# A change to a kernel

A Trainium2 kernel in Tile for eight cores. Each change is traced through the code before it is run; then its result is given, and at the end why.

## The inputs

From the reference program:

~~~python
kernel_name = 'mk_adaln_d1_jaxref_r8_0be8da'
~~~

The reference program's inputs, by name, type and shape, before any split over the cores:

~~~text
L0_attn_x: bfloat16 [8, 512, 128]
L0_attn_pre_norm_w: bfloat16 [128]
L0_attn_conv_w: bfloat16 [128, 1, 4]
L0_attn_conv_b: bfloat16 [128]
L0_attn_w_a: bfloat16 [128, 128]
L0_attn_w_i: bfloat16 [128, 128]
L0_attn_w_v: bfloat16 [128, 128]
L0_attn_out_proj_w: bfloat16 [128, 128]
L0_attn_decay_bias: bfloat16 [128]
L0_attn_ffn_norm_w: bfloat16 [128]
L0_attn_w_gate_up: bfloat16 [1024, 128]
L0_attn_w_down: bfloat16 [128, 512]
L0_ffn_gamma: bfloat16 [128]
L0_ffn_beta: bfloat16 [128]
L0_ffn_Wr: bfloat16 [128, 8]
L0_ffn_br: bfloat16 [8]
L0_ffn_W1: bfloat16 [8, 128, 512]
L0_ffn_b1: bfloat16 [8, 512]
L0_ffn_W2: bfloat16 [8, 512, 128]
L0_ffn_b2: bfloat16 [8, 128]
L0_c: bfloat16 [8, 128]
L0_wmod: bfloat16 [128, 768]
~~~

## The kernel

This version passes the check below.

~~~python
from contextlib import ExitStack
from concourse import mybir
from concourse.masks import make_identity
from concourse.replica_groups import PhysicalAddress, get_dma_mask_from_physical, logical_to_physical_core_id
F32 = mybir.dt.float32
BF = mybir.dt.bfloat16
ALU = mybir.AluOpType
ACT = mybir.ActivationFunctionType
AX = mybir.AxisListType
ET = mybir.EngineType
ALL = ("core_a", "core_b", "hbm")
LNEXP = "natural_log_exp_and_others"
def input_shard_spec():
    return {"L0_attn_x": (ALL, None, None), "L0_c": (ALL, None)}
def kernel(tc, ins, outs):
    nc = tc.nc
    pe, act, dve, pool, sp = nc.tensor, nc.scalar, nc.vector, nc.gpsimd, nc.sync
    out = outs[0]
    g = lambda k: ins[k][(slice(None),) * len(ins[k].shape)]
    with ExitStack() as es:
        sb = es.enter_context(tc.sbuf_pool(name="sb", bufs=1))
        ps = es.enter_context(tc.psum_pool(name="ps", bufs=1))
        def S(shape, dt, name):
            return sb.tile(shape, dt, name=name)
        def bank(tag, bufs, shape=(128, 512), dt=F32):
            return ps.tile(list(shape), dt, name=tag, tag=tag, bufs=bufs)
        V = lambda: bank("v", 1)
        W3 = lambda: bank("w", 3)
        turn = [0]
        def W():
            turn[0] += 1
            return W3() if turn[0] % 4 else V()
        TR = lambda: bank("tr", 1, (128, 512), BF)
        HV = lambda t_, h: t_[:, 256 * h:256 * h + 256]
        es.enter_context(tc.manual_schedule(engines={ET.PE, ET.Activation, ET.DVE, ET.Pool, ET.SP}))
        def load(t_, src, q=sp):
            q.dma_start(out=t_, in_=src)
        def col(k, q=sp):
            t_ = S([128, 1], BF, "c_" + k)
            src = g(k)
            load(t_[:], src.rearrange("a d -> d a") if len(src.shape) == 2 else src.rearrange("(d a) -> d a", a=1), q)
            return t_
        x_sb = S([128, 2, 2, 128], BF, "x_sb")
        xv = g("L0_attn_x")[0].rearrange("(h p j) d -> p h j d", p=128, j=2)
        load(x_sb[:, 0], xv[:, 0])
        load(x_sb[:, 1], xv[:, 1])
        act.preload_act_table_set(LNEXP)
        ident = S([128, 128], BF, "ident")
        make_identity(nc, ident[:])
        identf = S([128, 128], F32, "identf")
        pool.tensor_copy(identf[:], ident[:])
        wmod = S([128, 768], BF, "wmod")
        cw = S([128, 4], BF, "cw")
        wq = S([128, 3, 128], BF, "wq")
        cT = col("L0_c")
        load(wmod[:, 0:256], g("L0_wmod")[:, 0:256])
        load(wq[:, 1, :], g("L0_attn_w_a"), pool)
        load(wq[:, 0, :], g("L0_attn_w_v"))
        load(wq[:, 2, :], g("L0_attn_w_i"), pool)
        load(wmod[:, 256:768], g("L0_wmod")[:, 256:768])
        load(cw[:], g("L0_attn_conv_w").rearrange("d a k -> d (a k)"), pool)
        pnw = col("L0_attn_pre_norm_w", pool)
        cvb = col("L0_attn_conv_b")
        dcb = col("L0_attn_decay_bias")
        wo = S([128, 128], BF, "wo")
        load(wo[:], g("L0_attn_out_proj_w"))
        wgu = S([128, 2, 4, 128], BF, "wgu")
        load(wgu[:], g("L0_attn_w_gate_up").rearrange("(h p c) d -> p h c d", h=2, c=4))
        fnw = col("L0_attn_ffn_norm_w")
        wd = S([128, 128, 4], BF, "wd")
        load(wd[:], g("L0_attn_w_down").rearrange("d (p c) -> d p c", c=4))
        w1 = S([128, 8, 128, 4], BF, "w1")
        w2 = S([128, 8, 4, 128], BF, "w2")
        b1 = S([128, 8, 4], BF, "b1")
        def load_w2(lo, hi):
            load(w2[:, lo:hi], g("L0_ffn_W2")[lo:hi].rearrange("e (p c) h -> p e c h", c=4))
        def load_w1(lo, hi):
            load(w1[:, lo:hi], g("L0_ffn_W1")[lo:hi].rearrange("e d (p c) -> d e p c", c=4))
        load_w2(0, 2)
        load(b1[:], g("L0_ffn_b1").rearrange("e (p c) -> p e c", c=4))
        bet = col("L0_ffn_beta")
        load_w1(0, 4)
        load_w1(4, 8)
        load_w2(2, 4)
        load_w2(4, 8)
        gam = col("L0_ffn_gamma")
        wr = S([128, 8], BF, "wr")
        load(wr[:], g("L0_ffn_Wr"))
        b2 = S([8, 128], BF, "b2")
        load(b2[:], g("L0_ffn_b2"))
        br = S([128, 8], BF, "br")
        load(br[:], g("L0_ffn_br").rearrange("(a e) -> a e", a=1).to_broadcast([128, 8]))
        om = S([128, 128], BF, "om")
        dve.memset(om[:], 1.0 / 128)
        junk = S([128, 512], BF, "junk")
        dve.memset(junk[:], 0.0)
        eln = S([128, 1], F32, "eln")
        dve.memset(eln[:], 1e-5)
        erm = S([128, 1], F32, "erm")
        dve.memset(erm[:], 1e-6)
        hnT = S([128, 515], BF, "hnT")
        dve.memset(hnT[:, 0:3], 0.0)
        tmask = S([32, 4], F32, "tmask")
        ones1 = S([1, 128], BF, "ones1")
        dve.memset(ones1[:], 1.0)
        mhalf = S([128, 2], F32, "mhalf")
        pool.memset(mhalf[:], -0.5)
        onesc = S([128, 256], F32, "onesc")
        pool.memset(onesc[:], 1.0)
        dcb3 = S([128, 3], F32, "dcb3")
        pool.memset(dcb3[:], 0.0)
        rb1 = S([128, 8, 4], BF, "rb1")
        Cm = S([128, 128], BF, "Cm")
        pool.tensor_tensor(Cm[:], ident[:], om[:], op=ALU.subtract)
        pieces = [(0, 2), (2, 4)]
        every = [S([128, 8, 128 * (b - a)], BF, f"every{a}") for a, b in pieces]
        osb = lambda t: next(ev[:, 0, 128 * (t - a):128 * (t - a) + 128] for ev, (a, b) in zip(every, pieces) if a <= t < b)
        pool.memset(every[0][:, 1:8], 0.0)
        def warm(n, cols=256):
            t_ = bank("jk", 1)
            for _ in range(n):
                pe.matmul(t_[:, 0:cols], om[:], junk[:, 0:cols], start=True, stop=True)
        warm(12)
        xs = lambda h, j: x_sb[:, h, j, :]
        mv = S([128, 2, 2, 2], F32, "mv")
        st = S([128, 2, 2, 6], F32, "st")
        lnv = S([128, 2, 2], F32, "lnv")
        rs = S([128, 2, 2], F32, "rs")
        z = S([128, 2, 2, 128], F32, "z")
        ce_ = S([128, 1], F32, "ce_")
        sc_ = S([128, 1], BF, "sc_")
        mod = S([128, 6], F32, "mod")
        sa, ca, ga, sb_, cb, gb = [mod[:, i:i + 1] for i in range(6)]
        def stats(h):
            for j in range(2):
                dve.bn_stats(st[:, h, j, :], xs(h, j))
            for j in range(2):
                dve.bn_aggr(mv[:, h, j, :], st[:, h, j, :])
        def rstd(h):
            act.activation(lnv[:, h], mv[:, h, :, 1], ACT.Ln, bias=eln[:])
            act.activation(rs[:, h], lnv[:, h], ACT.Exp, scale=-0.5)
        hT = S([128, 512], F32, "hT")
        hb = S([128, 512], BF, "hb")
        sq = S([128, 2, 2, 128], BF, "sq")
        rr = S([128, 2, 2], F32, "rr")
        tj = lambda ap: ap.rearrange("d (p j) -> d j p", j=2)
        zps, m1 = [None, None], [None, None]
        def znorm(h, j):
            dve.tensor_scalar(z[:, h, j], xs(h, j), mv[:, h, j, 0:1], rs[:, h, j:j + 1], op0=ALU.subtract, op1=ALU.mult)
        def ztr(h):
            zps[h] = W()
            for j in range(2):
                pe.transpose(zps[h][:, j * 128:(j + 1) * 128], z[:, h, j], identf[:])
        def hmod(h):
            act.activation(sq[:, h].rearrange("d j p -> d (j p)"), zps[h][:, 0:256], ACT.Square, scale=ca, bias=sa)
            dve.tensor_scalar(tj(HV(hT, h)), zps[h][:, 0:256].rearrange("d (j p) -> d j p", j=2), ca, sa, op0=ALU.mult, op1=ALU.add)
        def rms1_stats(h):
            m1[h] = W()
            for j in range(2):
                pe.matmul(m1[h][:, j:j + 1], sq[:, h, j], om[:, 0:1], start=True, stop=True)
            act.activation(rr[:, h], m1[h][:, 0:2], ACT.Ln, bias=erm[:])
        def rms1_rows(h):
            for j in range(2):
                pe.matmul(tj(HV(m1[h], 1))[:, j], rr[:, h, j:j + 1].to_broadcast([128, 128]), identf[:], start=True, stop=True)
            dve.tensor_tensor(hnT[:, 3 + 256 * h:259 + 256 * h], HV(hT, h), HV(m1[h], 1), op=ALU.mult)
        for j in range(2):
            dve.bn_stats(st[:, 0, j, :], xs(0, j))
        for j in range(2):
            dve.bn_aggr(mv[:, 0, j, :], st[:, 0, j, :])
        act.activation(ce_[:], cT[:], ACT.Exp, scale=-1.0)
        rstd(0)
        dve.bn_stats(st[:, 1, 0, :], xs(1, 0))
        dve.bn_stats(st[:, 1, 1, :], xs(1, 1))
        dve.tensor_scalar(ce_[:], ce_[:], 1.0, None, op0=ALU.add)
        dve.bn_aggr(mv[:, 1, 0, :], st[:, 1, 0, :])
        dve.reciprocal(ce_[:], ce_[:])
        dve.bn_aggr(mv[:, 1, 1, :], st[:, 1, 1, :])
        rstd(1)
        dve.tensor_tensor(sc_[:], ce_[:], cT[:], op=ALU.mult)
        for h in range(2):
            for j in range(2):
                znorm(h, j)
        xT = S([128, 512], BF, "xT")
        xtp = ps.tile([128, 512], BF, name="xo", tag="xo", bufs=2)
        for h in range(2):
            for j in range(2):
                pe.transpose(xtp[:, 256 * h + 128 * j:256 * h + 128 * j + 128], xs(h, j), ident[:])
        mp = W()
        mpb = bank("xo", 2)
        def modcol(i, o):
            one = i in (1, 4)
            pe.matmul(o, wmod[:, 128 * i:128 * i + 128], sc_[:], start=True, stop=not one)
            if one:
                pe.matmul(o, ones1[:], ones1[:, 0:1], start=False, stop=True)
        wqp = TR()
        for j in range(3):
            pe.transpose(wqp[:, j * 128:(j + 1) * 128], wq[:, j, :], ident[:])
        for i in range(2):
            modcol(i, mp[:, i:i + 1])
        wqT = S([128, 3, 128], BF, "wqT")
        act.copy(wqT[:].rearrange("p a b -> p (a b)"), wqp[:, 0:384])
        act.copy(mod[:, 0:2], mp[:, 0:2])
        def xt_ev(h):
            act.copy(tj(HV(xT, h)), xtp[:, 256 * h:256 * h + 256].rearrange("d (j p) -> d j p", j=2))
        xt_ev(0)
        ztr(0)
        ztr(1)
        for i in range(2, 6):
            modcol(i, mpb[:, i:i + 1])
        scw = S([128, 4], F32, "scw")
        dve.tensor_tensor(scw[:], cw[:], pnw[:].to_broadcast([128, 4]), op=ALU.mult)
        wk = S([128, 4, 3, 128], BF, "wk")
        def taps(k):
            dve.tensor_scalar(wk[:, k].rearrange("p a b -> p (a b)"), wqT[:].rearrange("p a b -> p (a b)"), scw[:, k:k + 1], None, op0=ALU.mult)
        pool.tensor_copy(dcb3[:, 1:2], dcb[:])
        taps(0)
        taps(1)
        dve.tensor_copy(mod[:, 2:6], mpb[:, 2:6])
        hmod(0)
        hmod(1)
        warm(2)
        rms1_stats(0)
        bp = W()
        for j in range(3):
            pe.matmul(bp[:, j:j + 1], wqT[:, j, :], cvb[:], start=True, stop=True)
        act.activation(rr[:, 0], rr[:, 0], ACT.Exp, scale=-0.5)
        rms1_stats(1)
        act.activation(rr[:, 1], rr[:, 1], ACT.Exp, scale=-0.5)
        act.preload_act_table_set("sigmoid_and_others")
        taps(2)
        taps(3)
        bias = S([128, 3], F32, "bias")
        warm(2)
        rms1_rows(0)
        rms1_rows(1)
        dve.tensor_tensor(bias[:], bp[:, 0:3], dcb3[:], op=ALU.add)
        dve.reduce_sum(tmask[:], identf[0:32, 0:32].rearrange("p (t e) -> p t e", t=4), axis=AX.X)
        woT = S([128, 3, 128], BF, "woT")
        sgn = S([128, 2], F32, "sgn")
        m2 = mod[:, 2:6:3]
        pool.tensor_scalar(sgn[:], m2, 0.0, 2.0, op0=ALU.is_ge, op1=ALU.mult)
        pool.tensor_scalar(sgn[:], sgn[:], -1.0, None, op0=ALU.add)
        pool.tensor_tensor(m2, m2, sgn[:], op=ALU.mult)
        pool.tensor_scalar(m2, m2, 0.25, None, op0=ALU.max)
        pool.tensor_tensor(m2, m2, sgn[:], op=ALU.mult)
        gs = S([128, 2], BF, "gs")
        pool.tensor_copy(gs[:, 0:1], gb)
        pool.tensor_tensor(gs[:, 1:2], gb, sb_, op=ALU.mult)
        sbc = S([128, 1], BF, "sbc")
        pool.tensor_copy(sbc[:], sb_)
        Mcb = S([128, 128], BF, "Mcb")
        dga = S([128, 128], BF, "dga")
        dgaC = S([128, 128], BF, "dgaC")
        dve.tensor_scalar(dgaC[:], Cm[:], ga, None, op0=ALU.mult)
        dve.tensor_scalar(Mcb[:], Cm[:], cb, None, op0=ALU.mult)
        dve.tensor_scalar(dga[:], ident[:], ga, None, op0=ALU.mult)
        gc = S([128, 1], F32, "gc")
        pool.tensor_tensor(gc[:], gb, cb, op=ALU.mult)
        pool.memset(every[1][:, 1:8], 0.0)
        fnwf = S([128, 1], F32, "fnwf")
        gamf = S([128, 1], F32, "gamf")
        betB = S([128, 128], BF, "betB")
        b1f = S([128, 8, 4], F32, "b1f")
        csm = S([128, 1], BF, "csm")
        De = S([128, 1], F32, "De")
        csg = S([128, 1], F32, "csg")
        a = S([128, 512], F32, "a")
        ig = S([128, 512], F32, "ig")
        iv = S([128, 512], F32, "iv")
        a2 = S([128, 512], F32, "a2")
        def gate(h, j, q, c0=0):
            for k in range(4):
                pe.matmul(q[:, c0:c0 + 256], wk[:, k, j, :], hnT[:, k + 256 * h:k + 256 * h + 256], start=(k == 0), stop=(k == 3))
            return q
        qa0 = gate(0, 1, W())
        qa1 = gate(1, 1, W())
        qi0 = gate(0, 2, W())
        qi1 = gate(1, 2, W())
        gp = bank("xo", 2)
        for i in range(2):
            pe.matmul(gp[:, 128 * i:128 * i + 128], gs[:, i:i + 1].to_broadcast([128, 128]), ident[:], start=True, stop=True)
        pe.matmul(gp[:, 256:257], Cm[:], sbc[:], start=True, stop=True)
        qv = [gate(0, 0, bank("tr", 1)), gate(1, 0, bank("jk", 1))]
        wop = bank("xo", 2)
        pe.matmul(wop[:, 0:128], wo[:], ident[:], start=True, stop=True)
        pe.matmul(wop[:, 128:256], wo[:], dgaC[:], start=True, stop=True)
        pe.matmul(wop[:, 256:384], wo[:], dga[:], start=True, stop=True)
        gpa = S([128, 257], BF, "gpa")
        gbb, sgb = gpa[:, 0:128], gpa[:, 128:256]
        csb = S([128, 1], F32, "csb")
        act.activation(HV(a, 0), qa0[:, 0:256], ACT.Sigmoid, bias=bias[:, 1:2])
        xt_ev(1)
        act.activation(HV(a, 1), qa1[:, 0:256], ACT.Sigmoid, bias=bias[:, 1:2])
        act.activation(HV(ig, 0), qi0[:, 0:256], ACT.Sigmoid, bias=bias[:, 2:3])
        act.activation(HV(ig, 1), qi1[:, 0:256], ACT.Sigmoid, bias=bias[:, 2:3])
        act.preload_act_table_set("sqrt_and_others")
        ac = S([128, 512], F32, "ac")
        cd = S([128, 512], F32, "cd")
        w = S([128, 512], F32, "w_")
        s_ = S([128, 512], F32, "s_")
        rec = S([128, 512], BF, "rec")
        def decay(h):
            for n in range(4):
                if h == 0 and n % 2 == 0:
                    dve.tensor_scalar(HV(ac, n // 2), HV(a, n // 2), 1e-10, None, op0=ALU.max)
                c0 = 256 * h + 64 * n
                dve.tensor_tensor_scan(cd[:, c0:c0 + 64], ac[:, c0:c0 + 64], onesc[:, 0:64], 1e10, op0=ALU.mult, op1=ALU.mult)
        decay(0)
        decay(1)
        for h in range(2):
            pool.tensor_tensor(HV(a2, h), HV(a, h), HV(a, h), op=ALU.mult)
        pool.tensor_copy(fnwf[:], fnw[:])
        for h in range(2):
            pool.tensor_copy(HV(hb, h), HV(hT, h))
        pool.tensor_copy(betB[:], bet[:].to_broadcast([128, 128]))
        pool.tensor_scalar(rb1[:], b1[:], 0.0, None, op0=ALU.max)
        def ivm(h):
            dve.scalar_tensor_tensor(HV(iv, h), qv[h][:, 0:256], bias[:, 0:1], HV(ig, h), op0=ALU.add, op1=ALU.mult)
        def cdm(h):
            dve.scalar_tensor_tensor(HV(cd, h), HV(cd, h), 1.0, HV(iv, h), op0=ALU.min, op1=ALU.mult)
        ivm(0)
        ivm(1)
        cdm(0)
        cdm(1)
        wguT = S([128, 2, 4, 128], BF, "wguT")
        wdT = S([128, 4, 128], BF, "wdT")
        wdTc = S([128, 4, 128], BF, "wdTc")
        for h in range(2):
            act.activation(HV(w, h), HV(a2, h), ACT.Sqrt, scale=-1.0, bias=1.0)
        act.copy(woT[:].rearrange("p a b -> p (a b)"), wop[:, 0:384])
        act.copy(gpa[:], gp[:, 0:257])
        pool.tensor_copy(csb[:], gpa[:, 256:257])
        pool.tensor_scalar(csm[:], gpa[:, 256:257], 2.0 / 128, None, op0=ALU.mult)
        wgp = [ps.tile([128, 512], BF, name="w", tag="w", bufs=3), ps.tile([128, 512], BF, name="xo", tag="xo", bufs=2)]
        wdp = bank("tr", 1)
        def wgu_tr(hf):
            for c in range(4):
                pe.transpose(wgp[hf][:, c * 128:(c + 1) * 128], wgu[:, hf, c, :], ident[:])
        wgu_tr(0)
        b1ps = bank("jk", 1)
        b1v = b1ps[:, 0:32].rearrange("p (a b) -> p a b", a=8)
        pe.matmul(b1v, ident[:], b1[:], start=True, stop=False)
        def b1mm(es):
            for e in es:
                for c in range(4):
                    pe.matmul(b1v[:, e, c:c + 1], w1[:, e, :, c], bet[:], start=False, stop=False)
        b1mm(range(8))
        pe.matmul(b1ps[:, 0:32], ones1[:], junk[0:1, 0:32], start=False, stop=True)
        x1s = [W3(), W3()]
        m2 = V()
        xos = []
        for h in range(2):
            pe.matmul(x1s[h][:, 0:256], ident[:], HV(hb, h), start=True, stop=False)
        for c in range(4):
            pe.matmul(wdp[:, c * 128:(c + 1) * 128], wd[:, :, c], dgaC[:], start=True, stop=True)
        def warm2(n):
            for _ in range(n):
                pe.matmul(b1ps[:, 256:512], om[:], junk[:, 0:256], start=True, stop=True)
        def wgu_ev(h):
            act.activation(wguT[:, h].rearrange("p a b -> p (a b)"), wgp[h][:], ACT.Copy, scale=fnwf[:])
        wgu_ev(0)
        act.copy(b1f[:], b1v)
        for h in range(2):
            dve.scalar_tensor_tensor(HV(s_, h), HV(w, h), 1e-4, HV(cd, h), op0=ALU.max, op1=ALU.mult)
            dve.tensor_tensor_scan(HV(rec, h), HV(ac, h), HV(s_, h), rec[:, 255:256] if h else 0.0, op0=ALU.mult, op1=ALU.add)
        w2g = S([128, 8, 4, 128], BF, "w2g")
        def scale_w2(es):
            for e in es:
                pool.tensor_tensor(w2g[:, e], w2[:, e], gbb.unsqueeze(1).to_broadcast([128, 4, 128]), op=ALU.mult)
        scale_w2(range(2))
        sq2 = S([128, 512], BF, "sq2")
        hn2T = S([128, 512], BF, "hn2T")
        def xo_pre(h):
            xo = bank("xo", 2)
            xos.append(xo)
            pe.matmul(xo[:, 0:256], dgaC[:], HV(hb, h), start=True, stop=False)
            pe.matmul(xo[:, 0:256], Cm[:], HV(xT, h), start=False, stop=False)
            pe.matmul(xo[:, 0:256], woT[:, 1], HV(rec, h), start=False, stop=False)
        tk = lambda ap, h, j: tj(HV(ap, h))[:, j, :]
        bs = [None]
        def bs_mm(h, lhs, rhs, stop=False):
            for j in range(2):
                t = 2 * h + j
                pe.matmul(bs[0][:, t * 128:(t + 1) * 128], lhs(j), rhs(j), start=False, stop=stop)
        pe.matmul(x1s[0][:, 0:256], woT[:, 0], HV(rec, 0), start=False, stop=True)
        ces = [(e, c) for e in range(8) for c in range(4)]
        def cemm(n):
            for _ in range(n):
                e, c = ces.pop(0)
                pe.matmul(cp[:, e:e + 1], w2[:, e, c, :], rb1[:, e, c:c + 1], start=(c == 0), stop=(c == 3))
        rt = S([128, 4], F32, "rt")
        x1c = S([128, 512], F32, "x1c")
        def rms2_stats(h):
            for c in range(2):
                k = 256 * h + 128 * c
                pe.matmul(HV(m2, h)[:, c:c + 1], sq2[:, k:k + 128], om[:, 0:1], start=True, stop=True)
        def rms2_rows(h):
            for c in range(2):
                pe.matmul(HV(m2, h)[:, 128 * c:128 + 128 * c], rt[:, 2 * h + c:2 * h + c + 1].to_broadcast([128, 128]), identf[:], start=True, stop=True)
        def rms2_apply(h):
            dve.tensor_tensor(HV(hn2T, h), HV(x1c, h), HV(m2, h), op=ALU.mult)
        act.activation(HV(sq2, 0), x1s[0][:, 0:256], ACT.Square)
        wgu_tr(1)
        pe.matmul(b1ps[:, 40:41], csm[:].to_broadcast([128, 128]), gpa[:, 256:257], start=True, stop=True)
        warm2(2)
        rms2_stats(0)
        act.activation(rt[:, 0:2], m2[:, 0:2], ACT.Sqrt, bias=erm[:])
        warm2(1)
        pe.matmul(x1s[1][:, 0:256], woT[:, 0], HV(rec, 1), start=False, stop=True)
        xo_pre(0)
        act.activation(HV(sq2, 1), x1s[1][:, 0:256], ACT.Square)
        dve.tensor_copy(HV(x1c, 0), x1s[0][:, 0:256])
        dve.tensor_scalar(De[:], b1ps[:, 40:41], 0.5, 1e-5, op0=ALU.mult, op1=ALU.add)
        dve.reciprocal(rt[:, 0:2], rt[:, 0:2])
        rms2_rows(0)
        rms2_stats(1)
        dve.tensor_scalar(wguT[:, 1].rearrange("p a b -> p (a b)"), wgp[1][:], fnwf[:], None, op0=ALU.mult)
        dve.tensor_scalar(rt[:, 2:4], m2[:, 256:258], 1e-6, None, op0=ALU.add)
        pool.tensor_tensor(rt[:, 2:4], rt[:, 2:4], mhalf[:], op=ALU.pow)
        scale_w2(range(2, 3))
        act.preload_act_table_set("silu_and_others")
        wdp2 = bank("jk", 1)
        for c in range(4):
            pe.matmul(wdp2[:, c * 128:(c + 1) * 128], wd[:, :, c], dga[:], start=True, stop=True)
        xo_pre(1)
        act.copy(wdT[:].rearrange("p a b -> p (a b)"), wdp2[:])
        rms2_apply(0)
        dve.tensor_copy(HV(x1c, 1), x1s[1][:, 0:256])
        dve.tensor_copy(wdTc[:].rearrange("p a b -> p (a b)"), wdp[:])
        dgc = S([128, 128], BF, "dgc")
        av = S([128, 4, 512], BF, "av")
        sq3 = S([128, 512], BF, "sq3")
        sqg = S([128, 512], BF, "sqg")
        gB = S([128, 512], BF, "gB")
        hcb = S([128, 512], BF, "hcb")
        zb = S([128, 512], BF, "zb")
        zgg = S([128, 512], F32, "zgg")
        xnT = S([128, 512], BF, "xnT")
        cmp = S([128, 2, 6, 2], F32, "cmp")
        hc = xos
        def xo_down(h, cs):
            for c in cs:
                pe.matmul(xos[h][:, 0:256], wdTc[:, c, :], HV(av[:, c], h), start=False, stop=(c == 3))
        slp = S([128, 2, 256], F32, "slp")
        def glu(h, c):
            gp = V() if (h, c) == (1, 0) else W3()
            pe.matmul(gp[:, 0:256], wguT[:, 0, c, :], HV(hn2T, h), start=True, stop=True)
            pe.matmul(gp[:, 256:512], wguT[:, 1, c, :], HV(hn2T, h), start=True, stop=True)
            if (h, c) == (0, 0):
                act.activation(slp[:, 0], gp[:, 0:256], ACT.Silu)
                return gp
            if (h, c) == (1, 0):
                act.activation(slq[:, 0], gp[:, 0:256], ACT.Silu)
                act.copy(slq[:, 1], gp[:, 256:512])
                pool.tensor_tensor(HV(av[:, 0], 1), slq[:, 0], slq[:, 1], op=ALU.mult)
                return
            sl = sb.tile([128, 256], F32, name="sl", tag="sl", bufs=4)
            act.activation(sl[:], gp[:, 0:256], ACT.Silu)
            return lambda: dve.tensor_tensor(HV(av[:, c], h), sl[:], gp[:, 256:512], op=ALU.mult)
        slq = S([128, 2, 256], F32, "slq")
        cp = bank("tr", 1)
        lp = cp[:, 64:96]
        bs[0] = bank("jk", 1)
        bs_x = lambda h: bs_mm(h, lambda j: ident[:], lambda j: xs(h, j))
        bs_h = lambda h: bs_mm(h, lambda j: tk(hb, h, j), lambda j: dga[:])
        bs_r = lambda h: bs_mm(h, lambda j: tk(rec, h, j), lambda j: woT[:, 2])
        gp0 = glu(0, 0)
        av01 = glu(0, 1)
        act.copy(slp[:, 1], gp0[:, 256:512])
        pool.tensor_tensor(HV(av[:, 0], 0), slp[:, 0], slp[:, 1], op=ALU.mult)
        scale_w2(range(3, 4))
        rms2_rows(1)
        rms2_apply(1)
        av01()
        dve.tensor_scalar(dgc[:], ident[:], gc[:], None, op0=ALU.mult)
        glu(0, 2)()
        av03 = glu(0, 3)
        pe.matmul(bs[0][:].rearrange("p (a b) -> p a b", a=4), om[:], sgb.unsqueeze(1).to_broadcast([128, 4, 128]), start=True, stop=False)
        av03()
        glu(1, 0)
        av11 = glu(1, 1)
        xo_down(0, range(4))
        dve.tensor_copy(HV(hcb, 0), hc[0][:, 0:256])
        av11()
        glu(1, 2)()
        glu(1, 3)()
        bs_x(0)
        bs_x(1)
        pool.tensor_tensor(HV(sq3, 0), HV(hcb, 0), HV(hcb, 0), op=ALU.mult)
        pool.tensor_copy(gamf[:], gam[:])
        pool.tensor_tensor(csg[:], csb[:], gamf[:], op=ALU.mult)
        scale_w2(range(4, 8))
        gq = [None, None]
        def b2_g(h):
            gq[h] = W3() if h else V()
            pe.matmul(gq[h][:, 0:256], Mcb[:], HV(hcb, h), start=True, stop=True)
        def b2_stats(h):
            for i, (src, v) in enumerate(((sq3, om[:, 0:1]), (gB, csm[:]), (sqg, om[:, 0:1]))):
                for c in range(2):
                    k = 256 * h + 128 * c
                    pe.matmul(stb[:, 8 * h + 2 * i + c:8 * h + 2 * i + c + 1], src[:, k:k + 128], v, start=True, stop=True)
        def b2_rows(h, dst, k):
            for c in range(2):
                pe.matmul(dst[:, 128 * c:128 * c + 128], cmp[:, h, k, c:c + 1].to_broadcast([128, 128]), identf[:], start=True, stop=True)
        def b2_r3(h):
            act.activation(cmp[:, h, 1], stb[:, 8 * h:8 * h + 2], ACT.Ln, bias=eln[:])
            act.activation(cmp[:, h, 1], cmp[:, h, 1], ACT.Exp, scale=-0.5)
        def b2_v(h, mid=()):
            mid = iter(mid)
            fill = lambda: next(mid, lambda: None)()
            A, r3, pB, t, v, r4 = [cmp[:, h, i] for i in range(6)]
            s = stb[:, 8 * h:8 * h + 6]
            dve.tensor_scalar(A, s[:, 0:2], 1e-5, None, op0=ALU.add)
            fill()
            dve.reciprocal(pB, A)
            dve.tensor_tensor(t, r3, s[:, 2:4], op=ALU.mult)
            fill()
            dve.tensor_tensor(pB, pB, s[:, 4:6], op=ALU.mult)
            fill()
            dve.tensor_tensor(v, t, pB, op=ALU.add)
            for f in mid:
                f()
        def b2_r4(h):
            act.activation(cmp[:, h, 5], cmp[:, h, 4], ACT.Ln, bias=De[:])
            act.activation(cmp[:, h, 5], cmp[:, h, 5], ACT.Exp, scale=-0.5)
        def b2_zg(h):
            dve.scalar_tensor_tensor(HV(zgg, h), HV(gB, h), gamf[:], p3[h], op0=ALU.mult, op1=ALU.mult)
        def b2_z(h):
            dve.tensor_tensor(HV(zb, h), HV(hcb, h), p3[h], op=ALU.mult)
        def b2_xn(h, p4):
            dve.scalar_tensor_tensor(HV(xnT, h), HV(zgg, h), csg[:], p4[:, 0:256], op0=ALU.add, op1=ALU.mult)
        def bs_av(h, c0, c1):
            for c in range(c0, c1):
                bs_mm(h, lambda j: tk(av[:, c], h, j), lambda j: wdT[:, c, :])
        stb = W3()
        act.preload_act_table_set(LNEXP)
        brb = S([128, 8], F32, "brb")
        ce = S([128, 8], F32, "ce")
        cb2 = S([128, 8], F32, "cb2")
        tot = S([128, 1], F32, "tot")
        ddT = S([128, 4, 8], F32, "ddT")
        acc = S([128, 4, 128], F32, "acc")
        dd = S([32, 128], BF, "dd")
        ddd = S([32, 4, 128], BF, "ddd")
        b2_g(0)
        xo_down(1, range(3))
        bs_h(0)
        xo_down(1, (3,))
        dve.tensor_copy(HV(gB, 0), gq[0][:, 0:256])
        dve.tensor_tensor(HV(sqg, 0), HV(gB, 0), HV(gB, 0), op=ALU.mult)
        dve.tensor_copy(HV(hcb, 1), hc[1][:, 0:256])
        pe.matmul(cp[:, 48:56], betB[:], wr[:], start=True, stop=True)
        pe.matmul(cp[:, 8:16], b2[:], ident[0:8, 0:8], start=True, stop=True)
        cemm(12)
        b2_stats(0)
        bs_h(1)
        bs_r(0)
        b2_g(1)
        dve.tensor_tensor(HV(sq3, 1), HV(hcb, 1), HV(hcb, 1), op=ALU.mult)
        cemm(12)
        b2_r3(0)
        act.copy(HV(gB, 1), gq[1][:, 0:256])
        act.activation(HV(sqg, 1), gq[1][:, 0:256], ACT.Square)
        b2_v(0)
        b2_r4(0)
        p3 = [bank("xo", 2)[:, 0:256] for h in range(2)]
        b2_rows(0, p3[0], 1)
        dve.tensor_tensor(brb[:], cp[:, 48:56], br[:], op=ALU.add)
        b2_zg(0)
        b2_stats(1)
        b2_r3(1)
        bs_r(1)
        cemm(8)
        p4 = [W3(), V()]
        b2_rows(0, p4[0], 5)
        b2_rows(1, p3[1], 1)
        b2_v(1)
        b2_r4(1)
        b2_xn(0, p4[0])
        dve.tensor_scalar(ce[:], cp[:, 0:8], gb, None, op0=ALU.mult)
        b2_zg(1)
        dve.scalar_tensor_tensor(cb2[:], cp[:, 8:16], gb, ce[:], op0=ALU.mult, op1=ALU.add)
        b2_z(0)
        dve.reduce_sum(tot[:], cb2[:], axis=AX.X)
        dve.tensor_scalar(ddT[:], ce[:].unsqueeze(1).to_broadcast([128, 4, 8]), -1.0, tot[:], op0=ALU.mult, op1=ALU.add)
        bs_av(0, 0, 2)
        lg = S([128, 4, 8], F32, "lg")
        t8 = S([128, 4, 8], F32, "t8")
        G = S([128, 4, 8], F32, "G")
        mk = S([128, 4, 8], F32, "mk")
        sm = S([128, 4], F32, "sm")
        GT = S([32, 128], BF, "GT")
        bc = lambda ap: ap.to_broadcast([128, 4, 8])
        def logits(h):
            for j in range(2):
                t = 2 * h + j
                pe.matmul(lp[:, t * 8:t * 8 + 8], tk(xnT, h, j), wr[:], start=True, stop=True)
        def router(k):
            if k == 0:
                dve.tensor_tensor(lg[:], lp.rearrange("p (a b) -> p a b", a=4), brb[:].unsqueeze(1).to_broadcast([128, 4, 8]), op=ALU.add)
                for t in range(4):
                    dve.max(t8[:, t], lg[:, t])
            elif k == 1:
                dve.tensor_tensor(mk[:], lg[:], bc(t8[:, :, 1:2]), op=ALU.is_ge)
                dve.tensor_tensor(lg[:], lg[:], bc(t8[:, :, 0:1]), op=ALU.subtract)
            elif k == 2:
                act.activation(G[:], lg[:], ACT.Exp)
            elif k == 3:
                dve.reduce_sum(sm[:], G[:], axis=AX.X)
                dve.reciprocal(sm[:], sm[:])
                dve.tensor_tensor(G[:], G[:], mk[:], op=ALU.mult)
                dve.tensor_tensor(G[:], G[:], bc(sm[:].unsqueeze(2)), op=ALU.mult)
        h1s = {}
        def cols(hs):
            return (0, 512) if len(hs) == 2 else (256 * hs[0], 256 * hs[0] + 256)
        def up_(e, hs, on_dve=(2,), cs=range(4), alloc=W):
            lo, hi = cols(hs)
            h1 = h1s[e] if e in h1s else sb.tile([128, 4, 512], BF, name="h1", tag="h1", bufs=4)
            for c in cs:
                q = alloc()
                pe.matmul(q[:, 0:hi - lo], w1[:, e, :, c], xnT[:, lo:hi], start=True, stop=True)
                if c in on_dve:
                    dve.tensor_scalar(h1[:, c, lo:hi], q[:, 0:hi - lo], b1f[:, e, c:c + 1], 0.0, op0=ALU.add, op1=ALU.max)
                else:
                    act.activation(h1[:, c, lo:hi], q[:, 0:hi - lo], ACT.Relu, bias=b1f[:, e, c:c + 1])
            h1s[e] = h1
        ys = {}
        def dn(e, ts, tag=None):
            h1 = h1s[e]
            for t in ts:
                ys[e, t] = bank(tag, {"xo": 2, "w": 3}.get(tag, 1)) if tag else ys[e, t - 1]
                y = ys[e, t]
                for c in range(4):
                    pe.matmul(y[:, t * 128:(t + 1) * 128], tk(h1[:, c], t // 2, t % 2), w2g[:, e, c, :],
                              start=(c == 0), stop=(c == 3))
        def gating(e, ts):
            if True:
                for t in ts:
                    y = ys[e, t]
                    dve.scalar_tensor_tensor(osb(t) if e == 7 else acc[:, t], y[:, t * 128:(t + 1) * 128], G[:, t, e:e + 1],
                                             acc[:, t], op0=ALU.mult, op1=ALU.add)
        H0, H1, HB = (0,), (1,), (0, 1)
        def gtr():
            gtp = cp[0:32, 256:384]
            pe.transpose(gtp, G[:].rearrange("p t e -> p (t e)"), identf[:])
            act.copy(GT[:], gtp)
        A, B = (0, 1), (2, 3)
        def up(e, cs, on_dve=()):
            up_(e, HB, on_dve, cs)
        up_(0, H0, (), (0, 2), W3)
        b2_rows(1, p4[1], 5)
        b2_xn(1, p4[1])
        up_(0, H0, (), (1, 3), W3)
        turn[0] = 3
        logits(0)
        bs_av(0, 2, 3)
        logits(1)
        router(0)
        up_(0, H1, (1,))
        pe.transpose(cp[0:32, 128:256], ddT[:].rearrange("p t e -> p (t e)"), identf[:])
        router(1)
        b2_z(1)
        router(2)
        act.copy(dd[:], cp[0:32, 128:256])
        pool.tensor_tensor(ddd[:], dd[:].unsqueeze(1).to_broadcast([32, 4, 128]), tmask[:].unsqueeze(2).to_broadcast([32, 4, 128]), op=ALU.mult)
        bs_av(0, 3, 4)
        up(1, (0,))
        dn(0, (0,), "xo")
        router(3)
        up(1, (1,))
        bs_av(1, 0, 4)
        dn(0, (1,))
        gtr()
        up(1, (2,), (2,))
        for h in range(2):
            bs_mm(h, lambda j: tk(zb, h, j), lambda j: dgc[:])
        dn(0, (2,))
        up(1, (3,))
        pe.matmul(bs[0][:], GT[:], ddd[:].rearrange("p a b -> p (a b)"), start=False, stop=True)
        act.copy(acc[:].rearrange("p a b -> p (a b)"), bs[0][:])
        dn(0, (3,))
        up(2, (0,))
        T01, T23 = (0, 1), (2, 3)
        todo = [(0, T01), (0, T23)]
        u_ = [(e, c) for e in range(2, 8) for c in range(4)][1:]
        first = {(1, 0): "xo", (2, 0): "jk", (3, 0): "xo", (4, 0): "xo", (4, 2): "tr"}
        d_ = [(e, t, first.get((e, t)), ()) for e in range(1, 5) for t in range(4)]
        d_ = [(e, t, b, {3: (T01, T23)}.get(t, ()) if e < 4 else {1: (T01,), 3: (T23,)}.get(t, ())) for e, t, b, _ in d_]
        for e, b in ((5, "jk"), (6, "xo"), (7, "xo")):
            d_ += [(e, 0, b, ()), (e, 1, None, (T01,))]
        for e, b in ((5, "tr"), (6, "w"), (7, "w")):
            d_ += [(e, 2, b, ()), (e, 3, None, (T23,))]
        def down_step():
            e, t, b, ready = d_.pop(0)
            dn(e, (t,), b)
            todo.extend((e, ts) for ts in ready)
        def gate_step():
            if todo:
                gating(*todo.pop(0))
        k = 0
        while u_:
            for step in "UUDUD":
                if step == "U" and u_:
                    e, c = u_.pop(0)
                    k += 1
                    up(e, (c,), (c,) if k % 4 == 1 else ())
                    gate_step()
                elif step == "D":
                    down_step()
        while d_:
            down_step()
            gate_step()
        while todo:
            gate_step()
        with tc.collective(replica_groups=[list(range(8))], shared_outs=[ev[:, 1:8] for ev in every], sems=len(pieces)) as cc:
            for arm in tc.SwitchCoreId([ET.Pool], n=128):
                rank = arm.logical % 8
                first = arm.logical - rank
                pa = [PhysicalAddress.from_phys(logical_to_physical_core_id(first + k)) for k in range(8)]
                mask = [get_dma_mask_from_physical(pa[k].phys, pa[0].phys) if k else 0 for k in range(8)]
                for sem, ev in zip(cc.sems, every):
                    if rank:
                        cc.remote_dma(ev[:, rank], ev[:, 0], remote_sem=sem, pid=pa[0].pnc, routing_id=pa[0].rid, dma_engine_mask=mask[rank])
                    else:
                        cc.wait_entry_barrier(synchronizes=[ev[:, 1:8]])
                        cc.wait_inc(sem, sum(m.bit_count() for m in mask), acquire=[ev[:, 1:8]])
        for (a, b), ev in zip(pieces, every):
            for r0, r1 in ((0, 1), (1, 8)):
                sp.dma_start(out=out[r0:r1].rearrange("b (h p j) d -> p b h (j d)", h=2, j=2)[:, :, a // 2], in_=ev[:, r0:r1, :])
~~~

## The check

Each version is built for the chip and then run in the instruction-level simulator with its race detector on. The run must end, and the outputs must be finite and agree with the reference within bounds. A version can fail by a data race, a semaphore race, a deadlock, NaN or inf, wrong values, a read of memory that it has not written, or a refusal by the build. The simulator fills memory that was never written with NaN and refuses most reads of bytes that still belong to an earlier tile. Tile gives a tile its slot at its first write; tiles of one tag take their slots in the order in which the code first writes them, while other ready work may be reordered; a deadlock over slots is found when the kernel is built. The race detector takes semaphore waits and drains, with what follows from them, as order. Queue order serves between TensorE's matmuls and transposes, except in the row-tile case below; on another engine it does not order a compute instruction's write after an earlier compute instruction's read, whatever the distance. It also counts as data races, when nothing orders them, two engines on one PSUM bank and 32-partition quadrant, reads included; two matmuls from different row tiles of one tiling mode into one bank and quadrant; and two Pool instructions in which different Q7 cores both read or both write the same 16 partitions, the cores being counted from each operand's start partition. A wait on an engine's compute instruction covers its earlier compute instructions. Most reads of SBUF or PSUM bytes last written under another tensor's name are refused, padding included.

## Change 1, to the kernel above

~~~diff
--- before.py
+++ after.py
@@ -4,6 +4,7 @@
 from concourse.replica_groups import PhysicalAddress, get_dma_mask_from_physical, logical_to_physical_core_id
 F32 = mybir.dt.float32
 BF = mybir.dt.bfloat16
+FR = mybir.dt.float32r
 ALU = mybir.AluOpType
 ACT = mybir.ActivationFunctionType
 AX = mybir.AxisListType
@@ -49,6 +50,7 @@
         make_identity(nc, ident[:])
         identf = S([128, 128], F32, "identf")
         pool.tensor_copy(identf[:], ident[:])
+        identr = S([128, 128], FR, "identr")
         wmod = S([128, 768], BF, "wmod")
         cw = S([128, 4], BF, "cw")
         wq = S([128, 3, 128], BF, "wq")
@@ -105,6 +107,7 @@
         dve.memset(ones1[:], 1.0)
         mhalf = S([128, 2], F32, "mhalf")
         pool.memset(mhalf[:], -0.5)
+        pool.tensor_copy(identr[:], ident[:])
         onesc = S([128, 256], F32, "onesc")
         pool.memset(onesc[:], 1.0)
         dcb3 = S([128, 3], F32, "dcb3")
@@ -142,7 +145,8 @@
         hT = S([128, 512], F32, "hT")
         hb = S([128, 512], BF, "hb")
         sq = S([128, 2, 2, 128], BF, "sq")
-        rr = S([128, 2, 2], F32, "rr")
+        rr = S([128, 2, 2], FR, "rr")
+        rl = S([128, 2, 2], F32, "rl")
         tj = lambda ap: ap.rearrange("d (p j) -> d j p", j=2)
         zps, m1 = [None, None], [None, None]
         def znorm(h, j):
@@ -158,10 +162,10 @@
             m1[h] = W()
             for j in range(2):
                 pe.matmul(m1[h][:, j:j + 1], sq[:, h, j], om[:, 0:1], start=True, stop=True)
-            act.activation(rr[:, h], m1[h][:, 0:2], ACT.Ln, bias=erm[:])
+            act.activation(rl[:, h], m1[h][:, 0:2], ACT.Ln, bias=erm[:])
         def rms1_rows(h):
             for j in range(2):
-                pe.matmul(tj(HV(m1[h], 1))[:, j], rr[:, h, j:j + 1].to_broadcast([128, 128]), identf[:], start=True, stop=True)
+                pe.matmul(tj(HV(m1[h], 1))[:, j], rr[:, h, j:j + 1].to_broadcast([128, 128]), identr[:], start=True, stop=True)
             dve.tensor_tensor(hnT[:, 3 + 256 * h:259 + 256 * h], HV(hT, h), HV(m1[h], 1), op=ALU.mult)
         for j in range(2):
             dve.bn_stats(st[:, 0, j, :], xs(0, j))
@@ -223,9 +227,9 @@
         bp = W()
         for j in range(3):
             pe.matmul(bp[:, j:j + 1], wqT[:, j, :], cvb[:], start=True, stop=True)
-        act.activation(rr[:, 0], rr[:, 0], ACT.Exp, scale=-0.5)
+        act.activation(rr[:, 0], rl[:, 0], ACT.Exp, scale=-0.5)
         rms1_stats(1)
-        act.activation(rr[:, 1], rr[:, 1], ACT.Exp, scale=-0.5)
+        act.activation(rr[:, 1], rl[:, 1], ACT.Exp, scale=-0.5)
         act.preload_act_table_set("sigmoid_and_others")
         taps(2)
         taps(3)
@@ -388,7 +392,8 @@
             for _ in range(n):
                 e, c = ces.pop(0)
                 pe.matmul(cp[:, e:e + 1], w2[:, e, c, :], rb1[:, e, c:c + 1], start=(c == 0), stop=(c == 3))
-        rt = S([128, 4], F32, "rt")
+        rt = S([128, 4], FR, "rt")
+        rv = S([128, 4], F32, "rv")
         x1c = S([128, 512], F32, "x1c")
         def rms2_stats(h):
             for c in range(2):
@@ -396,7 +401,7 @@
                 pe.matmul(HV(m2, h)[:, c:c + 1], sq2[:, k:k + 128], om[:, 0:1], start=True, stop=True)
         def rms2_rows(h):
             for c in range(2):
-                pe.matmul(HV(m2, h)[:, 128 * c:128 + 128 * c], rt[:, 2 * h + c:2 * h + c + 1].to_broadcast([128, 128]), identf[:], start=True, stop=True)
+                pe.matmul(HV(m2, h)[:, 128 * c:128 + 128 * c], rt[:, 2 * h + c:2 * h + c + 1].to_broadcast([128, 128]), identr[:], start=True, stop=True)
         def rms2_apply(h):
             dve.tensor_tensor(HV(hn2T, h), HV(x1c, h), HV(m2, h), op=ALU.mult)
         act.activation(HV(sq2, 0), x1s[0][:, 0:256], ACT.Square)
@@ -404,19 +409,19 @@
         pe.matmul(b1ps[:, 40:41], csm[:].to_broadcast([128, 128]), gpa[:, 256:257], start=True, stop=True)
         warm2(2)
         rms2_stats(0)
-        act.activation(rt[:, 0:2], m2[:, 0:2], ACT.Sqrt, bias=erm[:])
+        act.activation(rv[:, 0:2], m2[:, 0:2], ACT.Sqrt, bias=erm[:])
         warm2(1)
         pe.matmul(x1s[1][:, 0:256], woT[:, 0], HV(rec, 1), start=False, stop=True)
         xo_pre(0)
         act.activation(HV(sq2, 1), x1s[1][:, 0:256], ACT.Square)
         dve.tensor_copy(HV(x1c, 0), x1s[0][:, 0:256])
         dve.tensor_scalar(De[:], b1ps[:, 40:41], 0.5, 1e-5, op0=ALU.mult, op1=ALU.add)
-        dve.reciprocal(rt[:, 0:2], rt[:, 0:2])
+        dve.reciprocal(rt[:, 0:2], rv[:, 0:2])
         rms2_rows(0)
         rms2_stats(1)
         dve.tensor_scalar(wguT[:, 1].rearrange("p a b -> p (a b)"), wgp[1][:], fnwf[:], None, op0=ALU.mult)
-        dve.tensor_scalar(rt[:, 2:4], m2[:, 256:258], 1e-6, None, op0=ALU.add)
-        pool.tensor_tensor(rt[:, 2:4], rt[:, 2:4], mhalf[:], op=ALU.pow)
+        dve.tensor_scalar(rv[:, 2:4], m2[:, 256:258], 1e-6, None, op0=ALU.add)
+        pool.tensor_tensor(rt[:, 2:4], rv[:, 2:4], mhalf[:], op=ALU.pow)
         scale_w2(range(2, 3))
         act.preload_act_table_set("silu_and_others")
         wdp2 = bank("jk", 1)
@@ -437,6 +442,7 @@
         zgg = S([128, 512], F32, "zgg")
         xnT = S([128, 512], BF, "xnT")
         cmp = S([128, 2, 6, 2], F32, "cmp")
+        rc = S([128, 2, 2, 2], FR, "rc")
         hc = xos
         def xo_down(h, cs):
             for c in cs:
@@ -501,14 +507,15 @@
                     pe.matmul(stb[:, 8 * h + 2 * i + c:8 * h + 2 * i + c + 1], src[:, k:k + 128], v, start=True, stop=True)
         def b2_rows(h, dst, k):
             for c in range(2):
-                pe.matmul(dst[:, 128 * c:128 * c + 128], cmp[:, h, k, c:c + 1].to_broadcast([128, 128]), identf[:], start=True, stop=True)
+                pe.matmul(dst[:, 128 * c:128 * c + 128], rc[:, h, k // 4, c:c + 1].to_broadcast([128, 128]), identr[:], start=True, stop=True)
         def b2_r3(h):
             act.activation(cmp[:, h, 1], stb[:, 8 * h:8 * h + 2], ACT.Ln, bias=eln[:])
-            act.activation(cmp[:, h, 1], cmp[:, h, 1], ACT.Exp, scale=-0.5)
+            act.activation(rc[:, h, 0], cmp[:, h, 1], ACT.Exp, scale=-0.5)
         def b2_v(h, mid=()):
             mid = iter(mid)
             fill = lambda: next(mid, lambda: None)()
             A, r3, pB, t, v, r4 = [cmp[:, h, i] for i in range(6)]
+            r3 = rc[:, h, 0]
             s = stb[:, 8 * h:8 * h + 6]
             dve.tensor_scalar(A, s[:, 0:2], 1e-5, None, op0=ALU.add)
             fill()
@@ -522,7 +529,7 @@
                 f()
         def b2_r4(h):
             act.activation(cmp[:, h, 5], cmp[:, h, 4], ACT.Ln, bias=De[:])
-            act.activation(cmp[:, h, 5], cmp[:, h, 5], ACT.Exp, scale=-0.5)
+            act.activation(rc[:, h, 1], cmp[:, h, 5], ACT.Exp, scale=-0.5)
         def b2_zg(h):
             dve.scalar_tensor_tensor(HV(zgg, h), HV(gB, h), gamf[:], p3[h], op0=ALU.mult, op1=ALU.mult)
         def b2_z(h):
~~~

### Trace

1. The hunks, in order.
- `FR = mybir.dt.float32r` adds a dtype name.
- `identr`, [128,128] FR in `sb`, is created. It is filled by `pool.tensor_copy(identr[:], ident[:])` after the `mhalf` memset.
- `rr` becomes FR and `rl` [128,2,2] F32 is added. The Ln in `rms1_stats` now writes `rl`, and the Exp reads `rl` and writes `rr`.
- `rms1_rows` uses `identr` as moving operand. Its output is still the `m1[h]` bank, columns 256 to 511, step 2.
- `rt` becomes FR and `rv` [128,4] F32 is added. Sqrt and the 1e-6 add write `rv`; reciprocal and the Pool pow write `rt`. `rms2_rows` uses `identr`.
- `rc` [128,2,2,2] FR is added. The Exp in `b2_r3` writes `rc[:, h, 0]` and the Exp in `b2_r4` writes `rc[:, h, 1]`. `b2_rows` reads `rc[:, h, k // 4]`, and `b2_v` rebinds `r3`.
- No semaphore, PSUM tag or bank count changes.

2. `identr`: who writes it before its first read? `make_identity(nc, ident[:])` fills `ident`, then the Pool copy writes all 128 by 128 elements of `identr`. The first reader is `rms1_rows(0)`, which comes far later in the text. It is a named tile, so Tile records the read after write and places the wait from Pool to PE. The values are 0 and 1, exact in BF and in any rounded fp32. `ident` starts at partition 0, so each Q7 core reads and writes its own 16 partitions. The copy after `pool.memset(mhalf[:], -0.5)` touches different bytes, and `onesc` after it does too. The read of `ident` is on the engine and cores that made it, with Tile holding the dependency; `pool.tensor_copy(identf[:], ident[:])` has the same shape. Closed.

3. `rr` and `rl` by hand.
- h=0: `rms1_stats(0)` writes `m1[0][:, 0:2]` by two matmuls. Ln with `erm` writes `rl[:, 0]`, two elements.
- Then `act.activation(rr[:, 0], rl[:, 0], ACT.Exp, scale=-0.5)` writes `rr[:, 0]`, two elements.
- h=1: the same for `rl[:, 1]` and `rr[:, 1]`.
- `rms1_rows(0)` reads `rr[:, 0, 0:1]` and `rr[:, 0, 1:2]`; `rms1_rows(1)` reads `rr[:, 1, ...]`. All four elements are written under the name `rr`.

Does any old reader or writer of `rr` remain? The names occur only in `rms1_stats`, the two Exp lines and `rms1_rows`, and all are converted. Splitting the in-place operation also removes a write after write on ACT, of Ln and Exp into `rr`. Closed.

4. Is the float32r matmul legal? Both operands are FR: `rr[...].to_broadcast([128, 128])` stationary and `identr[:]` moving, so no matmul mixes FR with F32. The output is an F32 PSUM tile. K=128, M=128 and N=128 keep the output within one 2 KiB bank. The language description says an explicit weight load is not for fp32 or fp32r, because matmul loads those itself, and only `pe.matmul` is used. The Trainium skill on PSUM names float32r matmuls as an existing kind that forces col_grp to 0xf. With 128 output partitions all four quadrants are written anyway, so the cleared region is the same.

5. Is the strided output of `rms1_rows` a fault? `tj(HV(m1[h], 1))[:, j]` is columns 256+j, 258+j, ..., 510+j: 128 elements of 4 bytes, step 2.
- j=0 clears the bank's bits and writes the even columns.
- j=1 clears bits again and writes the odd columns. Data is kept, and nothing accumulates.

Each address is a multiple of 4, so element alignment holds. The Trainium skill's PSUM page says non-contiguous patterns slow matmuls. It does not state a float32r rule on output step or on an even start, so a build rule there stays possible but unshown. Rows for `rms2_rows` and `b2_rows` have unit step, 128 wide. This remains the residual risk.

6. Stationary step 0: the broadcast element is one 4-byte FR word per partition, start offset 4·(2h+j) bytes, aligned to its size. The contraction gives out[m, n] = sum over p of rr[p]·identr[p, n] = rr[n], as before. Closed on value.

7. `rt` and `rv`.
- ACT Sqrt writes `rv[:, 0:2]` from `m2[:, 0:2]`; `dve.reciprocal(rt[:, 0:2], rv[:, 0:2])` follows; `rms2_rows(0)` reads `rt[:, 0:1]` and `rt[:, 1:2]`.
- Then `rms2_stats(1)` gives `m2[:, 256:258]`, DVE writes `rv[:, 2:4]`, and Pool writes `rt[:, 2:4]` with `mhalf` and pow. `rms2_rows(1)` reads 2:3 and 3:4.

Does Pool touch PSUM? Its operands are `rv`, `mhalf` and `rt`, all in SBUF. The output is FR where it was F32, which is 4 bytes wide; the arithmetic is an fp32 path with a rounded store. Columns 0:2 are read by PE while Pool writes 2:4 of the same tile: disjoint bytes. Closed, apart from whether the builder accepts FR as a Pool output, for which no printed line gives a refusal.

8. `rc` indices. `b2_rows(0, p3[0], 1)`: k // 4 = 0, written by `b2_r3(0)`. `b2_rows(0, p4[0], 5)`: k // 4 = 1, written by `b2_r4(0)`. `b2_rows(1, p3[1], 1)` gives `rc[:, 1, 0]` after `b2_r3(1)`, and `b2_rows(1, p4[1], 5)` gives `rc[:, 1, 1]` after `b2_r4(1)`. No k other than 1 and 5 is used. All slots are written before their reads.

9. `b2_v`: could `r3` still name the old slot? `r3 = rc[:, h, 0]` rebinds it before `dve.tensor_tensor(t, r3, s[:, 2:4], op=ALU.mult)`. `cmp[:, h, 1]` would hold the logarithm, but nothing else reads it. The multiply has an FR input from SBUF and an F32 input from PSUM. That is one PSUM tensor input, within the VectorE limit. `r4` is unpacked and not used. `b2_v(0)` follows `b2_r3(0)` in text, and `b2_v(1)` follows `b2_r3(1)`. Closed.

10. Precision. The FR stores round the reciprocal standard deviations. The results scale `hT`, `x1c`, `zgg` and `hcb`, and land in BF `hnT`, `hn2T`, `xnT` and `zb`, whose 8-bit significand is coarser. The Trainium skill does not give the width of float32r. A router tie within that distance could flip, but BF `xnT` already sets a larger noise. `gating` and the softmax keep F32, and `gtr` still uses `identf` with an F32 `G`. The remaining uses of `identf` (`ztr`, `tmask`, the `ddT` transpose) are with F32 partners. The accumulator check for low precision has no new reduction: each FR output is an elementwise store.

11. Order and hangs. The engine of every replaced instruction is unchanged. One Pool copy is added early, depending only on `ident`. No new slot sharing appears, as each added tile has its own name. `b2_rows` writes the same `p3` and `p4` banks as before, so the bank accesses of PE against DVE and ACT keep their Tile dependencies. Closed.

12. Weighing. No unwritten read, wrong index, new unordered access or mixed FR/F32 matmul turned up. The riskiest new access is the float32r matmul into the step-2 columns of `m1[h]`. The line `tj(HV(m1[h], 1))[:, j]` gives 128 aligned fp32 words in one bank and meets the stated rules, but an unstated build rule for float32r outputs would refuse it. The forecast is a pass, with refusal by the build as the main alternative.

Verdict before the run: it passes the check (chance of passing: 62 in 100).

### Result

The version was refused by the build.

~~~text
ValueError: Not accumulating in float32! This might be a precision bug. Fix or silence `with nc.allow_low_precision(reason=...):`
~~~

## Trying a fix

The message names no line, only an output not kept in float32. No reduction of this kernel has an FR output: the three `reduce_sum` calls write F32 tiles. FR outputs come from copies, Exp, the Pool `pow` and `dve.reciprocal(rt[:, 0:2], rv[:, 0:2])`. Copies, activations and `tensor_tensor` write BF elsewhere in the kernel that passes, but every `reciprocal` there writes F32 (`ce_`, `rt`, `pB`, `sm`). So the likely cause is that the builder asks F32 of a reciprocal's output, and `rt = S([128, 4], FR, "rt")` took that away. A repair can finish the reciprocal in F32 and round afterwards in an elementwise copy. In place in `rv`, then a copy to `rt`, keeps the float32r matmul. No other reciprocal writes FR.

~~~diff
--- before.py
+++ after.py
@@ -417,5 +417,6 @@
         dve.tensor_copy(HV(x1c, 0), x1s[0][:, 0:256])
         dve.tensor_scalar(De[:], b1ps[:, 40:41], 0.5, 1e-5, op0=ALU.mult, op1=ALU.add)
-        dve.reciprocal(rt[:, 0:2], rv[:, 0:2])
+        dve.reciprocal(rv[:, 0:2], rv[:, 0:2])
+        dve.tensor_copy(rt[:, 0:2], rv[:, 0:2])
         rms2_rows(0)
         rms2_stats(1)
~~~

The reciprocal then writes F32 as before the change, and `rt[:, 0:2]` is filled by a copy before `rms2_rows(0)`. Tile orders the two DVE instructions through `rv`; no tile or bank is added. The main risks are that the message meant the Pool `pow`, the only other FR-writing operation with no low-precision precedent, or that the refusal hid a build rule on the step-2 float32r output in `rms1_rows`. A pass is more likely than not. Chance of passing: 66 in 100.

The patched version was refused by the build.

~~~text
(Matmult: I-295)Source Kernel "test_kernel:timed_kernel"File "kernel.py",line 168 [INTERNAL_ERROR] [NCC_IXCG864] ISA check failed - Please open a support ticket at https:/issues/new. You may also be able to obtain more information using the 'XLA_IR_DEBUG' and 'XLA_HLO_DEBUG' environment variables.
~~~

### A second try, on top of the first

The float32 complaint is gone, so the first cause is borne out; a fault that it hid now shows. The message names a Matmult at kernel line 168. Counting from the hunk that begins at new line 162 with `m1[h] = W()`, line 168 is the `pe.matmul` of `rms1_rows`. Its output `tj(HV(m1[h], 1))[:, j]` takes columns 256+j to 510+j with step 2. `rms2_rows` and `b2_rows` have the same float32r operands and step-0 stationary, but write 128 adjacent columns. The likely cause is that the ISA check refuses the stepped output once `rr` and `identr` are float32r. A repair can write each j as a contiguous block and interleave elsewhere: the DVE multiply can read the blocks and view `hT` and `hnT` through `tj`.

~~~diff
--- before.py
+++ after.py
@@ -166,6 +166,6 @@
         def rms1_rows(h):
             for j in range(2):
-                pe.matmul(tj(HV(m1[h], 1))[:, j], rr[:, h, j:j + 1].to_broadcast([128, 128]), identr[:], start=True, stop=True)
-            dve.tensor_tensor(hnT[:, 3 + 256 * h:259 + 256 * h], HV(hT, h), HV(m1[h], 1), op=ALU.mult)
+                pe.matmul(HV(m1[h], 1)[:, 128 * j:128 * j + 128], rr[:, h, j:j + 1].to_broadcast([128, 128]), identr[:], start=True, stop=True)
+            dve.tensor_tensor(tj(hnT[:, 3 + 256 * h:259 + 256 * h]), tj(HV(hT, h)), HV(m1[h], 1).rearrange("d (j p) -> d j p", j=2), op=ALU.mult)
         for j in range(2):
             dve.bn_stats(st[:, 0, j, :], xs(0, j))
~~~

Each matmul now writes 128 adjacent words, at columns 256 and 384. The multiply covers the same 256 elements: position (j, p) of all three views is token 2p+j of `hT` and `hnT` and word 128j+p of the bank, so values and written bytes are unchanged. No tile, bank or wait is added. The risk is that the check objects to the step-0 float32r stationary instead, which all three row helpers share; the message does not name the operand. Chance of passing: 80 in 100.

The patched version passed the check.

The pass confirms that both refusals are gone; the patched version was not run on a chip. The patch cures both faults for the check and keeps every float32r matmul, at the price of one extra DVE copy. Neither message names an operand, so both causes were guesses. Whether the step, an odd start or something else met the ISA check was not tested alone. "the only other FR-writing operation with no low-precision precedent" is too strong: Exp had written only F32 before too. A DVE add of 1e-6 and a Pool pow, as for `rt[:, 2:4]`, could also replace the Sqrt and the reciprocal together; this was not tried.

## Why change 1 failed

The build has two rules here. The first goes by the output dtype of `dve.reciprocal`: float32 passes and float32r is refused unless the check is silenced with `nc.allow_low_precision`, although float32r also takes 4 bytes and the operation accumulates nothing. The rule comes from the message and the repair. Before the change `rt` was F32. The other float32r writers, which are the Exp activations, the copies and the Pool pow, build as they stand.

The second rule concerns the matmul of `rms1_rows`. With the first refusal gone, the build rejected it while its output had step 2, and accepted it with the same operands once each j wrote 128 adjacent words. Only the operands are float32r: the output is an F32 PSUM tile, so "the step-2 float32r output" in the first try names it wrongly. The stationary step of 0 stayed, so that step is not the fault. The runs point to the output's pattern, but do not separate its step from its start. Before the change both operands were F32, and the same stepped output built.

On a chip. The build refuses this version, so no program exists and nothing reaches a chip.

The trace in hindsight. Step 10 went wrong: "The accumulator check for low precision has no new reduction: each FR output is an elementwise store." That the stores are elementwise is true; what fails is the assumption that the check looks only at reductions. Step 7 asked about a float32r output only for Pool and let the DVE reciprocal through. The printed diff gave the place: of the float32r destinations, only `rt[:, 0:2]` is written by a `dve` instruction, and step 10 itself named a check for low precision. Knowing that the builder puts reciprocal under that check settles it; the name of the check alone does not.

Step 5 put the main doubt on the step-2 output of the float32r matmul. That doubt was well placed: it is the matmul of the second refusal, and the patched version builds with contiguous output. Step 11 says that the engine of each replaced instruction and the bank accesses are unchanged, which the code bears out. Its "total near 100 KiB" was never added up; the tiles come to about 125 KiB.

To carry over. When a tile's dtype changes from float32 to float32r, list every instruction that writes it and test each against the builder's output-dtype checks: `dve.reciprocal` is refused a float32r output unless the check is silenced, so let it write F32 and round in a copy. Then list every matmul that reads the tile and look for a stepped PSUM output: contiguous blocks, with any interleaving left to the engine that reads the bank, are the form that built here.
